# A change to a kernel

A Trainium2 kernel in raw Bass. Each change is traced through the code before it is run; then its result is given, and at the end why.

## The inputs

The reference program's inputs, by name, type and shape:

~~~text
x: float32 [16, 128, 256]
ctx_512: float32 [16, 128, 64]
L0_attn_conv_w: float32 [8192, 1, 4]
L0_attn_w_qkv: float32 [256, 8192]
L0_attn_w_z: float32 [256, 4096]
L0_attn_w_b: float32 [256, 32]
L0_attn_w_a: float32 [256, 32]
L0_attn_w_out: float32 [4096, 256]
L0_attn_dt_bias: float32 [32]
L0_attn_A_log: float32 [32]
L0_attn_norm_w: float32 [128]
L0_ffn_Wr: float32 [256, 7]
L0_ffn_br: float32 [7]
L0_ffn_gate_bias: float32 [7]
L0_ffn_Wup: float32 [7, 256, 256]
L0_ffn_bup: float32 [7, 256]
L0_ffn_Wgate: float32 [7, 256, 256]
L0_ffn_bgate: float32 [7, 256]
L0_ffn_Wdown: float32 [7, 256, 256]
L0_ffn_bdown: float32 [7, 256]
L0_ffn_Wsu: float32 [256, 256]
L0_ffn_bsu: float32 [256]
L0_ffn_Wsg: float32 [256, 256]
L0_ffn_bsg: float32 [256]
L0_ffn_Wsd: float32 [256, 256]
L0_ffn_bsd: float32 [256]
~~~

## The kernel

This version passes the check below. Parts that the changes do not touch are left out, as marked.

~~~python
import concourse.bass as bass
from concourse import mybir
from contextlib import ExitStack
B, S, H = 16, 128, 256
HV, HK = 32, 16
NSTEP = 4 * HK
LAG3, LAG4 = 8, 9
EARLY = 5
SLOTS = 9
RING = 12
NT = NSTEP + LAG4
NEG = -1.0e30
C_ONE, C_NW, C_M2, C_MQ, C_M1, C_PH, C_MH = 0, 1, 2, 3, 7, 9, 13
C_DG, C_NK, C_R2, C_SK, C_NQ, C_SS, C_RR, C_XS = 184, 24, 32, 144, 48, 96, 112, 128
C_DT, C_AL = 144, 176
W_KQ, W_V, W_Z = 0, 512, 1024
Q_BUP, Q_BGT, Q_WR, Q_BR, Q_GB, Q_W8, Q_MK = 0, 16, 32, 48, 56, 64, 72
Q_ST, Q_AG, Q_RS = 96, 192, 224
Q_MX, Q_RC, Q_XO = 256, 288, 320
Q_G, Q_BG, Q_F1, Q_F2, Q_T, Q_S, Q_P = 576, 608, 640, 672, 704, 736, 768
Q_ST2, Q_AG2, Q_RS2 = 832, 844, 848
XB, UB, SB = 4096, 16384, 17408
INV_OPS = 39
SEMS = """ld_x ld_small ld_kq ld_v ld_z ld_wo0 ld_wo1 ld_rows0 ld_rows1 ld_ctx ld_c st_rows st_out
# ... lines 25 to 32 left out
score smax exp w_tr wt_act wt_dve pv ot_sb o_tr att ln0 pow0 ln1 pow1
x2_tr x2_T gate_mm route route_exp p_tr p_T bias_mm y_bias
up u gate g_silu glu down y_exp""".split()
PE_ORDER = ("s0 s1 s2 ua0 T1 ua1 s3 s4 s5 r2 ub0 ub1 r0 n s6 s7 ga0 ga1 r3 w0 w1 gb0 r1 w2 w3 gb1 r4 w4 da0 v0 w5 w6 "
            "da1 t0 w7 db0 db1 v1").split()
ACT_ORDER = "s0 E1 ua0 s1 ua1 s2 r2 s3 ub0 s4 ub1 s5 r0 n s6 ga0 s7 ga1 r3 w0 w1 gb0 w2 w3 gb1 w4 e0 w5 w6 w7".split()
DVE_ORDER = "s0 s1 s2 X1 s3 s4 s5 r2 s6 s7 ga0 ga1 r1 w0 w1 gb0 w2 w3 gb1 r4 w4 da0 w5 w6 x0 da1 w7 db0 db1".split()
POOL_ORDER = "X1 n".split()
def mixed_steps(order):
    for b in range(B + 5):
        e0 = 2 * (b - 5)
        for step in order:
            kind, i = step[0], int(step[-1]) if step[-1].isdigit() else 0
            if kind in "swvetx" and b < B:
                yield kind, b, i
            elif kind in "VETX" and 0 <= b - 1 < B:
                yield kind.lower(), b - 1, i
            elif kind == "n" and b + 1 < B:
                yield kind, b + 1, 0
            elif step in ("r0", "r1") and 4 <= b <= B and b % 4 == 0:
                yield step, b // 4 - 1, 0
            elif step in ("r2", "r3", "r4") and 5 <= b <= B + 1 and b % 4 == 1:
                yield step, b // 4 - 1, 0
            elif kind in "ugd" and b >= 5:
                yield kind, e0 + (step[1] == "b"), i
        if b >= 5 and e0 % 8 == 6:
            yield "f", e0 // 8, 0
def decoder_layer(nc, x, ctx_kv, conv_w, w_qkv, w_z, w_b, w_a, w_out, dt_bias, a_log, norm_w,
                  wr, br, gate_bias, wup, bup, wgate, bgate, wdown, bdown, wsu, bsu, wsg, bsg, wsd, bsd,
                  out):
    f32 = mybir.dt.float32
    f32r = mybir.dt.float32r
    ALU = mybir.AluOpType
    ACT = mybir.ActivationFunctionType
    AX = mybir.AxisListType
    st = ExitStack()
    with st:
        width = {}
        def sb(name, *dims):
            n = 1
            for d in dims:
                n *= d
            t = st.enter_context(nc.sbuf_tensor(name, [128, n], f32))
            width[name] = n
            return t
        def at(t, off, dims, p0=0, pn=128):
            w = width[t.name]
            return bass.AP(t, p0 * w + off, [[w, pn]] + [list(d) for d in dims])
        PS = [st.enter_context(nc.psum_tensor(f"ps{i}", [128, 512], f32)) for i in range(8)]
        for i in range(8):
            width[PS[i].name] = 512
        def ps(i, off=0, dims=((1, 512),), p0=0, pn=128):
            return at(PS[i], off, dims, p0, pn)
        sem = {k: st.enter_context(nc.semaphore("s_" + k)) for k in SEMS}
        sem_e = [st.enter_context(nc.semaphore(f"s_ld_e{e8}")) for e8 in range(8)]
        ld_rows = [sem["ld_rows0"], sem["ld_rows1"]]
        ld_wo = [sem["ld_wo0"], sem["ld_wo1"]]
        scratch = nc.dram_tensor("decay_rows", [HV, B, S], f32).ap()
        x_scr = nc.dram_tensor("x_blocks", [2, 4, 32, 32, 32], f32).ap()
        tt_scr = nc.dram_tensor("tt_blocks", [2, 4, 32, 32, 32], f32).ap()
        tn_scr = nc.dram_tensor("tn_blocks", [2, 4, 32, 32, 32], f32).ap()
        Y = sb("Y", B, H)
        BP = sb("BP", SLOTS, 8, 2, 128)
        TTF = sb("TTF", 8, 128)
        TA = sb("TA", 8, 64)
        U1 = sb("U1", 8, 32)
        U2 = sb("U2", 8, 64)
        WO = sb("WO", 2, 2, 256)
        EB = sb("EB", 2, 2, 4, 128)
        A1 = sb("A1", 2, 4, 128)
        A2 = sb("A2", 2, 4, 128)
        SQ = sb("SQ", 4, 2, 128)
        Q2 = sb("Q2", 4, 128)
        SZ = sb("SZ", 2, 4, 2, 128)
        DL = sb("DL", 8, 128)
        X = sb("X", 32, 32)
        TI = sb("TI", 32, 32)
        TM = sb("TM", 1024)
        UT = sb("UT", 256)
        HJ = sb("HJ", B, HV)
        CW = sb("CW", 64, 4)
        IDN = sb("IDN", 128)
        TRI = sb("TRI", 128)
        SM = sb("SM", 208)
        with ExitStack() as first:
            def sbr(name, n, dt=f32r):
                t = first.enter_context(nc.sbuf_tensor(name, [128, n], dt))
                width[name] = n
                return t
            XH, XL = sbr("XH", 4096), sbr("XL", 4096)
            WH, WL = sbr("WH", 1536), sbr("WL", 1536)
            WR = sbr("WR", 1536, f32)
            VV = sbr("VV", 1024, f32)
        KB = sb("KB", 32, 128)
        SC = sb("SC", 32, 128)
        WT = sb("WT", 32, 128)
        full = [[1, 1024]]
        idn = at(IDN, 0, [[1, 128]])
        one = at(SM, C_ONE, [[1, 1]])
        pr8 = range(8)
        def q(off, dims, p0=0, pn=128):
            return at(A1, off, dims, p0, pn)
        def kq_buf(n):
            return A2 if n < 6 and n % 2 else A1
        def z_half(m, i):
            return at(SZ, (m % 2) * 1024 + i * 512, [[1, 512]])
        def slot(n, off, dims, p0=0, pn=128):
            return at(BP, (n % SLOTS) * 2048 + off, dims, p0, pn)
        def y_row(b):
            return at(Y, b * 256, [[1, 256]])
        def x2_buf(g):
            return (A2, SZ)[g % 2]
        def u_buf(idx, off, dims):
            return at(BP, UB + off, dims) if idx % 2 == 0 else at(DL, off, dims)
        def s_buf(idx, off, dims):
            return at(SQ, off, dims) if idx % 2 == 0 else at(BP, SB + off, dims)
        def we(e8, part):
            return XB + e8 * 1536 + part * 512
        with nc.Block() as block:
# ... lines 152 to 164 left out
                def load_kq(hk):
                    if hk:
                        sp.wait_ge(sem["lo_kq"], hk)
                    for i, c in enumerate((HK * 128 + hk * 128, hk * 128)):
                        sp.dma_start(at(WR, W_KQ + i * 128, [[256, 2], [1, 128]]),
                                     w_qkv[:, c:c + 128].rearrange("(k p) n -> p k n", p=128)).then_inc(sem["ld_kq"], 16)
                def load_v(hk):
                    c = 2 * HK * 128 + 2 * hk * 128
                    if hk:
                        sp.wait_ge(sem["lo_v"], hk)
                    sp.dma_start(at(WR, W_V, [[256, 2], [1, 256]]),
                                 w_qkv[:, c:c + 256].rearrange("(k p) n -> p k n", p=128)).then_inc(sem["ld_v"], 16)
                def load_z(hk):
                    if hk:
                        sp.wait_ge(sem["lo_z"], hk)
                    else:
                        sp.wait_ge(sem["ba_ps"], 2)
                    sp.dma_start(at(WR, W_Z, [[256, 2], [1, 256]]),
                                 w_z[:, hk * 256:hk * 256 + 256].rearrange("(k p) n -> p k n", p=128)).then_inc(sem["ld_z"], 16)
                def load_wo(hk):
                    if hk >= 2:
                        sp.wait_ge(sem["out_mm"], 2 * (4 * (hk - 2) + 3) + 2)
                    sp.dma_start(at(WO, (hk % 2) * 512, [[256, 2], [1, 256]]),
                                 w_out[hk * 256:hk * 256 + 256, :].rearrange("(v p) n -> p v n", p=128)).then_inc(ld_wo[hk % 2], 16)
                def store_x(n):
                    j, g = divmod(n, 4)
                    sp.wait_ge(sem["bp"], 2 * n + 2)
                    if j >= 2:
                        sp.wait_ge(sem["ld_xb"], 16 * (j - 1))
                    for c in range(4):
                        sp.dma_start(x_scr[j % 2, c, 8 * g:8 * g + 8].rearrange("i s t -> s i t"),
                                     slot(n, 32 * c, [[256, 8], [1, 32]], 32 * c, 32)).then_inc(sem["st_x"], 16)
                def load_x(j):
                    sp.wait_ge(sem["st_x"], 256 * (j + 1))
                    if j:
                        sp.wait_ge(sem["inv"], INV_OPS * j)
                    sp.dma_start(at(X, 0, full), x_scr[j % 2].rearrange("c i s t -> (c i) (s t)")).then_inc(sem["ld_xb"], 16)
                def store_t(j):
                    sp.wait_ge(sem["inv"], INV_OPS * (j + 1))
                    if j >= 2:
                        sp.wait_ge(sem["ld_tt"], 256 * (j - 1))
                    sp.dma_start(tt_scr[j % 2].rearrange("c i s t -> (c i) (s t)"), at(TI, 0, full)).then_inc(sem["st_t"], 16)
                    sp.wait_ge(sem["tn"], j + 1)
                    if j >= 2:
                        sp.wait_ge(sem["ld_ta"], 192 * (j - 1))
                    sp.dma_start(tn_scr[j % 2].rearrange("c i s t -> (c i) (s t)"), at(TM, 0, full)).then_inc(sem["st_tn"], 16)
                def load_ta(m):
                    j, g = divmod(m, 4)
                    if g == 0:
                        sp.wait_ge(sem["st_tn"], 16 * (j + 1))
                    if m:
                        sp.wait_ge(sem["u2"], m)
                    for c, off in enumerate((0, 32, 0)):
                        sp.dma_start(at(TA, off, [[64, 8], [1, 32]], 32 * c, 32),
                                     tn_scr[j % 2, c, 8 * g:8 * g + 8].rearrange("i s t -> s i t")).then_inc(sem["ld_ta"], 16)
                def load_tt(m):
                    j, g = divmod(m, 4)
                    if g == 0:
                        sp.wait_ge(sem["st_t"], 16 * (j + 1))
                    if m:
                        sp.wait_ge(sem["d_mm"], 2 * m)
                    else:
                        sp.wait_ge(sem["zeros"], 1)
                    for c in range(4):
                        sp.dma_start(at(TTF, 32 * c, [[128, 8], [1, 32]], 32 * c, 32),
                                     tt_scr[j % 2, c, 8 * g:8 * g + 8].rearrange("i s t -> s i t")).then_inc(sem["ld_tt"], 16)
                def load_rows(n):
                    hk, g = divmod(n, 4)
                    if n >= 2:
                        sp.wait_ge(sem["bp"], 2 * (n - 2) + 2)
                    for v in range(2):
                        h = 2 * hk + v
                        sp.dma_start(at(EB, (n % 2) * 1024 + v * 512, [[1, 512]]),
                                     scratch[h:h + 1, 4 * g:4 * g + 4, :].rearrange("o b t -> o (b t)").broadcast_to([128, 512])
                                     ).then_inc(ld_rows[n % 2], 16)
# ... lines 240 to 302 left out
            def _(pool):
                cst = sem["cst"]
                def select(ap, pattern, base, cm, fill, op, then):
                    pool.wait_ge(cst, then - 1)
                    pool.affine_select(out=ap, in_=ap, compare_op=op, fill=fill, base=base, pattern=pattern,
                                       channel_multiplier=cm).then_inc(cst, 1)
                def split_lo(name, off, j):
                    pool.wait_ge(sem["hi_" + name], j + 1)
                    pool.tensor_tensor(at(WL, off, [[1, 512]]), at(WR, off, [[1, 512]]), at(WH, off, [[1, 512]]).bitcast(f32),
                                       ALU.subtract).then_inc(sem["lo_" + name], 1)
                def scale_wo(hk):
                    w = at(WO, (hk % 2) * 512, [[1, 512]])
                    pool.wait_ge(ld_wo[hk % 2], 16 * (hk // 2 + 1))
                    if hk == 0:
                        pool.wait_ge(sem["ld_small"], 96)
                    pool.tensor_scalar(w, w, at(SM, C_NW, [[1, 1]]), 1.0, ALU.mult, ALU.mult).then_inc(sem["wo_scaled"], 1)
# ... lines 319 to 331 left out
                def block_keys(b):
                    pool.wait_ge(sem["x1_T"], 2 * b + 2)
                    if b >= 2:
                        pool.wait_ge(sem["score"], 8 * (b - 1))
                    elif b == 0:
                        pool.wait_ge(sem["d_mm"], 2 * NSTEP)
                        pool.wait_ge(sem["cc"], 5)
                    for hf in range(2):
                        pool.tensor_tensor(at(KB, (b % 2) * 1024 + hf * 512, [[128, 4], [1, 128]]),
                                           at(X, 512 + (b % 2) * 256 + hf * 128, [[0, 4], [1, 128]]),
                                           q(Q_MK, [[1, 4], [0, 128]]), ALU.mult).then_inc(sem["kb"], 1)
# ... lines 343 to 424 left out
                        pool.wait_ge(sem["ld_ctx"], 16)
                        pool.tensor_copy(at(EB, 0, [[9, 128], [1, 8]]), at(TI, 0, [[8, 128], [1, 8]])).then_inc(sem["cc"], 1)
                        block_keys(0)
                for kind, a, i in mixed_steps(POOL_ORDER):
                    if kind == "n":
                        block_keys(a)
                    elif kind == "x":
# ... lines 432 to 440 left out
            def _(act):
                def split_hi(name, off, j):
                    act.wait_ge(sem["ld_" + name], (32 if name == "kq" else 16) * (j + 1))
                    if j and name == "kq":
                        act.wait_ge(sem["kq_proj"], 8 * j)
                    if j and name == "v":
                        act.wait_ge(sem["v_proj"], 8 * j)
                    if j and name == "z":
                        act.wait_ge(sem["z_mm"], 8 * j)
                    act.activation(at(WH, off, [[1, 512]]), at(WR, off, [[1, 512]]), ACT.Copy).then_inc(sem["hi_" + name], 1)
                def kq_tap3(n):
                    back = n - 2 if n < 6 else n - 1
                    if back >= 0:
                        act.wait_ge(sem["kq_mm"], 2 * back + 2)
                        act.wait_ge(sem["sq"], back + 1)
                    if n == 0:
                        act.wait_ge(sem["ld_small"], 96)
                    for i, tile in enumerate((HK + n // 4, n // 4)):
                        act.wait_ge(sem["kq_proj"], 2 * n + 1 + i)
                        act.activation(at(kq_buf(n), i * 512, [[1, 512]]), ps(i), ACT.Copy,
                                       scale=at(CW, tile * 4 + 3, [[1, 1]])).then_inc(sem["kq_tap3"], 1)
                def decay_exp(n):
                    act.wait_ge(sem["dec"], 2 * n + 2)
                    act.activation(at(EB, (n % 2) * 1024, full), at(EB, (n % 2) * 1024, full), ACT.Exp).then_inc(sem["dec_exp"], 1)
                def x1_T(b):
                    act.wait_ge(sem["x1_tr"], b + 1)
                    if b >= 2:
                        act.wait_ge(sem["score"], 8 * (b - 1))
                    if b == 0:
                        act.wait_ge(sem["inv"], INV_OPS * HK)
                    act.activation(at(X, (b % 2) * 256, [[1, 256]]), ps(4, 0, [[1, 256]]), ACT.Copy,
                                   scale=8.0 ** -0.5).then_inc(sem["x1_T"], 1)
                    if b >= 2:
                        act.wait_ge(sem["kb"], 2 * (b - 1))
                    act.activation(at(X, 512 + (b % 2) * 256, [[1, 256]]), ps(4, 256, [[1, 256]]), ACT.Copy).then_inc(sem["x1_T"], 1)
                for i in range(8):
                    act.wait_ge(sem["x_raw"], i + 1)
                    act.activation(at(XH, i * 512, [[1, 512]]), at(BP, i * 512, [[1, 512]]), ACT.Copy).then_inc(sem["x_hi"], 1)
                split_hi("kq", W_KQ, 0)
                kq_tap3(0)
# ... lines 481 to 488 left out
                for n in range(NT):
# ... lines 490 to 505 left out
                    if s3:
                        act.wait_ge(sem["t64"], m + 1)
                        act.activation(at(TA, 0, [[64, 8], [1, 32]], 32, 32), ps(6, 256, [[1, 256]], 32, 32),
                                       ACT.Copy).then_inc(sem["t64_sb"], 1)
                    if sv:
                        if vn:
# ... lines 512 to 536 left out
                            act.activation(at(DL, i * 512, [[1, 512]]), ps(4 + i), ACT.Copy).then_inc(sem["on_T"], 1)
                    if s1:
                        act.wait_ge(sem["r2"], n + 1)
                        for b in range(4):
                            act.wait_ge(sem["kq_mm"], 2 * n + 1 + b // 2)
                            act.activation(at(SQ, b * 256, [[1, 256]]), ps(2 + b // 2, (b % 2) * 256, [[1, 256]]), ACT.Copy,
                                           scale=at(SM, C_R2 + b, [[1, 1]])).then_inc(sem["kqs"], 1)
                    if s3:
                        if s4:
                            act.wait_ge(sem["out_mm"], 2 * k + 2)
                        for i in range(2):
                            act.wait_ge(sem["d_mm"], 2 * m + 1 + i)
                            act.activation(at(DL, i * 512, [[1, 512]]), ps(4 + i), ACT.Copy).then_inc(sem["delta"], 1)
                    if sv:
                        act.wait_ge(sem["v_conv"], 6 * vn + 6)
                        act.activation(at(A2, 0, full), at(A2, 0, full), ACT.Silu).then_inc(sem["v_silu"], 1)
                    if EARLY <= n and n + 1 < NSTEP:
# ... lines 554 to 571 left out
                    if m == NSTEP - 1:
                        act.wait_ge(sem["ld_ctx"], 16)
                        act.wait_ge(sem["o_mm"], 2 * (NSTEP - 7) + 2)
                        for g in range(4):
                            act.activation(at(BP, 8 * g, [[32, 128], [1, 8]]), at(TI, 0, [[8, 128], [1, 8]]),
                                           ACT.Copy).then_inc(sem["ctx_rep"], 1)
                        x1_T(0)
                for kind, a, i in mixed_steps(ACT_ORDER):
                    if kind == "s":
                        act.wait_ge(sem["smax"], 8 * a + i + 1)
                        if a:
                            act.wait_ge(sem["w_tr"], 8 * (a - 1) + i + 1)
                        for h in range(4):
                            t = act.activation(at(SC, i * 512 + h * 128, [[1, 128]]), ps(5 + i % 3, h * 128, [[1, 128]]),
                                               ACT.Exp, bias=q(Q_MX + 4 * i + h, [[1, 1]]))
                        t.then_inc(sem["exp"], 1)
                    elif kind == "w" and i % 2:
                        act.wait_ge(sem["w_tr"], 8 * a + i + 1)
                        if a:
                            act.wait_ge(sem["pv"], 2 * (a - 1) + i // 4 + 1)
                        act.activation(at(WT, i * 512, [[1, 512]]), ps(5 + i % 3), ACT.Copy).then_inc(sem["wt_act"], 1)
                    elif kind == "n":
                        x1_T(a)
                    elif kind == "e":
                        act.wait_ge(sem["pv"], 2 * a + i + 1)
                        act.activation(at(TTF, i * 512, [[1, 512]]), ps(4), ACT.Copy).then_inc(sem["ot_sb"], 1)
                    elif kind == "r0":
                        for kt in range(2):
                            act.wait_ge(sem["x2_tr"], 2 * a + kt + 1)
                            if a >= 2:
                                act.wait_ge(sem["up"], 16 * (a - 1))
                            act.activation(at(x2_buf(a), kt * 512, [[1, 512]]), ps(2 + kt), ACT.Copy).then_inc(sem["x2_T"], 1)
                    elif kind == "r2":
                        act.wait_ge(sem["route"], 22 * a + 19)
                        act.activation(q(Q_T, [[8, 4], [1, 7]]), q(Q_G, [[8, 4], [1, 7]]), ACT.Exp).then_inc(sem["route_exp"], 1)
                    elif kind == "r3":
                        act.wait_ge(sem["p_tr"], a + 1)
                        if a:
                            act.wait_ge(sem["bias_mm"], 2 * a)
                        act.activation(at(U2, 0, [[1, 512]], 0, 8), ps(2, 0, [[1, 512]], 0, 8), ACT.Copy).then_inc(sem["p_T"], 1)
                    elif kind == "u":
                        act.wait_ge(sem["up"], 2 * a + i + 1)
                        if a >= 2:
                            act.wait_ge(sem["glu"], 2 * (a - 2) + 2)
                        if a == 0:
                            act.wait_ge(sem["bias_T"], 1)
                        act.activation(u_buf(a, i * 512, [[1, 512]]), ps(i), ACT.Identity,
                                       bias=q(Q_BUP + 8 * i + a % 8, [[1, 1]])).then_inc(sem["u"], 1)
# ... lines 620 to 626 left out
            def _(dve):
                def tap(name, n, buf, tiles, s):
                    for i, tile in enumerate(tiles):
                        acc = at(buf, i * 512 + s, [[128, 4], [1, 128 - s]])
                        if s == 1:
                            dve.wait_ge(sem[name + "_tap3"], 2 * n + 1 + i)
                        else:
                            dve.wait_ge(sem[name + "_conv"], 6 * n + 2 * (s - 2) + i + 1)
                        dve.scalar_tensor_tensor(acc, ps(i, 0, [[128, 4], [1, 128 - s]]), at(CW, tile * 4 + 3 - s, [[1, 1]]), acc,
                                                 ALU.mult, ALU.add).then_inc(sem[name + "_conv"], 1)
                def kq_tap(n, s):
                    tap("kq", n, kq_buf(n), (HK + n // 4, n // 4), s)
                def v_tap(n, s):
                    tap("v", n, A2, (32 + 2 * (n // 4), 33 + 2 * (n // 4)), s)
# ... lines 641 to 711 left out
                def pump(room):
                    nonlocal spare
                    spare = min(spare, 0.0) + room * rate
                    while spare > 0 and under_way:
                        cost = next(under_way[0], 0)
                        if cost == 0:
                            under_way.pop(0)
                        spare -= cost
                def norm_x1(g):
                    dve.wait_ge(sem["y_add"], 2 * (NSTEP - 4 + g) + 2)
# ... lines 722 to 733 left out
                def apply_x1(g):
                    dve.wait_ge(sem["ln_pow"], g + 1)
                    for b in range(4 * g, 4 * g + 4):
                        dve.tensor_scalar(y_row(b), y_row(b), q(Q_AG + 2 * b, [[1, 1]]), q(Q_RS + b, [[1, 1]]),
                                          ALU.subtract, ALU.mult).then_inc(sem["x1"], 1)
                def norm_rows(b, stats, aggr, rs, ln, power):
                    dve.bn_stats(q(stats, [[1, 6]]), y_row(b)).then_inc(ln, 1)
                    dve.wait_ge(ln, 4 * b + 1)
                    dve.bn_aggr(q(aggr, [[1, 2]]), q(stats, [[1, 6]])).then_inc(ln, 1)
                    dve.wait_ge(ln, 4 * b + 2)
                    dve.tensor_scalar(q(rs, [[1, 1]]), q(aggr + 1, [[1, 1]]), 1e-5, None, ALU.add).then_inc(ln, 1)
                    dve.wait_ge(power, b + 1)
                    dve.tensor_scalar(y_row(b), y_row(b), q(aggr, [[1, 1]]), q(rs, [[1, 1]]), ALU.subtract,
                                      ALU.mult).then_inc(ln, 1)
# ... lines 748 to 796 left out
                for n in range(NT):
# ... lines 798 to 848 left out
                            dve.wait_ge(sem["kqs"], 4 * n)
                        dve.reciprocal(at(SM, C_R2, [[1, 4]]), at(SM, C_NK, [[1, 4]])).then_inc(sem["r2"], 1)
# ... lines 851 to 864 left out
                                dve.wait_ge(sem["y_add"], 2 * (k - 4) + 1 + i)
                            dve.tensor_tensor(yo, yo, ps(7 - i), ALU.add).then_inc(sem["y_add"], 1)
                    if s1:
                        dve.wait_ge(sem["kqs"], 4 * n + 4)
# ... lines 869 to 888 left out
                    if m == NSTEP - 1:
                        dve.wait_ge(sem["bias_tr"], 1)
                        dve.tensor_copy(q(0, [[1, 32]]), ps(3, 0, [[1, 32]])).then_inc(sem["bias_T"], 1)
                rt = sem["route"]
                def r(off):
                    return q(off, [[8, 4], [1, 7]])
                def rb(off):
                    return q(off, [[1, 4], [0, 7]])
                def top(f, c):
                    dve.wait_ge(rt, c)
                    dve.tensor_reduce(q(Q_S, [[1, 4]]), r(Q_BG), AX.X, ALU.max).then_inc(rt, 1)
                    dve.wait_ge(rt, c + 1)
                    dve.tensor_tensor(r(Q_T), r(Q_BG), rb(Q_S), ALU.is_equal).then_inc(rt, 1)
                    dve.wait_ge(rt, c + 2)
                    dve.tensor_tensor(r(Q_T), r(Q_T), q(Q_W8, [[0, 4], [1, 7]]), ALU.mult).then_inc(rt, 1)
                    dve.wait_ge(rt, c + 3)
                    dve.tensor_reduce(q(Q_S, [[1, 4]]), r(Q_T), AX.X, ALU.max).then_inc(rt, 1)
                    dve.wait_ge(rt, c + 4)
                    dve.tensor_tensor(r(f), r(Q_T), rb(Q_S), ALU.is_equal).then_inc(rt, 1)
                    dve.wait_ge(rt, c + 5)
                    dve.scalar_tensor_tensor(r(Q_BG), r(f), NEG, r(Q_BG), ALU.mult, ALU.add).then_inc(rt, 1)
                for kind, a, i in mixed_steps(DVE_ORDER):
                    if kind == "s":
                        dve.wait_ge(sem["score"], 8 * a + i + 1)
                        if a:
                            dve.wait_ge(sem["exp"], 8 * (a - 1) + i + 1)
                        dve.tensor_reduce(q(Q_MX + 4 * i, [[1, 4]]), ps(5 + i % 3, 0, [[128, 4], [1, 128]]), AX.X, ALU.max,
                                          negate=True).then_inc(sem["smax"], 1)
                    elif kind == "w" and i % 2 == 0:
                        dve.wait_ge(sem["w_tr"], 8 * a + i + 1)
                        if a:
                            dve.wait_ge(sem["pv"], 2 * (a - 1) + i // 4 + 1)
                        dve.tensor_copy(at(WT, i * 512, [[1, 512]]), ps(5 + i % 3)).then_inc(sem["wt_dve"], 1)
                    elif kind == "x":
                        att, rc = sem["att"], Q_RC + 16 * i
                        dve.wait_ge(sem["o_tr"], 2 * a + i + 1)
                        dve.reciprocal(q(rc, [[4, 4], [1, 4]]), ps(4, 8, [[32, 4], [128, 4]])).then_inc(att, 1)
                        dve.wait_ge(att, 5 * a + 2 * i + 1)
                        dve.tensor_tensor(q(Q_XO + 128 * i, [[32, 4], [8, 4], [1, 8]]), ps(4, 0, [[32, 4], [128, 4], [1, 8]]),
                                          q(rc, [[4, 4], [1, 4], [0, 8]]), ALU.mult).then_inc(att, 1)
                        if i:
                            dve.wait_ge(att, 5 * a + 4)
                            dve.tensor_tensor(y_row(a), y_row(a), q(Q_XO, [[1, 256]]), ALU.add).then_inc(att, 1)
                            dve.wait_ge(att, 5 * a + 5)
                            norm_rows(a, Q_ST2, Q_AG2, Q_RS2, sem["ln0"], sem["pow0"])
                    elif kind == "r1":
# ... lines 935 to 949 left out
                        dve.wait_ge(rt, c + 17)
                        dve.tensor_reduce(q(Q_S, [[1, 4]]), r(Q_G), AX.X, ALU.max).then_inc(rt, 1)
                        dve.wait_ge(rt, c + 18)
                        dve.tensor_tensor(r(Q_G), r(Q_G), rb(Q_S), ALU.subtract).then_inc(rt, 1)
                    elif kind == "r2":
                        c = 22 * a + 19
                        dve.wait_ge(sem["route_exp"], a + 1)
                        dve.tensor_reduce(q(Q_S, [[1, 4]]), r(Q_T), AX.X, ALU.add).then_inc(rt, 1)
                        dve.wait_ge(rt, c + 1)
                        dve.reciprocal(q(Q_S, [[1, 4]]), q(Q_S, [[1, 4]])).then_inc(rt, 1)
# ... lines 960 to 989 left out
            def _(pe):
                def three(out, sa, sb_, ma, mb, kt):
                    pe.matmul(out, sa, ma, start=(kt == 0), stop=False)
                    pe.matmul(out, sa, mb, start=False, stop=False)
                    return pe.matmul(out, sb_, ma, start=False, stop=(kt == 1))
                def proj(bank, off, g):
                    for kt in range(2):
                        w, xo = off + kt * 256, kt * 2048 + g * 512
                        t = three(ps(bank), at(WH, w, [[1, 128]]), at(WL, w, [[1, 128]]), at(XH, xo, [[1, 512]]),
                                  at(XL, xo, [[1, 512]]), kt)
                    return t
                def kq_proj(n):
# ... lines 1002 to 1006 left out
                    for i in range(2):
                        if vn >= 0:
                            pe.wait_ge(sem["v_conv"], 6 * vn + 5 + i)
                        elif n:
                            pe.wait_ge(sem["kq_conv"], 6 * (n - 1) + 5 + i)
# ... lines 1012 to 1015 left out
                def q_norms(n):
                    pe.wait_ge(sem["sq"], n + 1)
                    pe.wait_ge(sem["kqs"], 4 * n + 4)
                    for b in range(4):
                        t = pe.matmul(ps(3, b, [[1, 1]]), at(Q2, b * 128, [[1, 128]]), one, start=True, stop=True)
                    t.then_inc(sem["nq_mm"], 1)
                def x1_tr(b):
                    pe.wait_ge(sem["x1"], b + 1)
                    if b >= 2:
                        pe.wait_ge(sem["att"], 5 * (b - 2) + 4)
                    elif b:
                        pe.wait_ge(sem["on_T"], 2 * NSTEP - 1)
                    else:
                        pe.wait_ge(sem["delta"], 2 * NSTEP - 1)
                    for kt in range(2):
                        pe.transpose(ps(4, kt * 128, [[1, 128]]), at(Y, b * 256 + kt * 128, [[1, 128]]), idn)
                    if b == 0:
                        pe.wait_ge(sem["ctx_rep"], 4)
                    for hf in range(2):
                        t = pe.transpose(ps(4, 256 + hf * 128, [[1, 128]]), at(BP, b * 256 + hf * 128, [[1, 128]]), idn)
                    t.then_inc(sem["x1_tr"], 1)
                pe.wait_ge(sem["ld_x"], 16)
                pe.wait_ge(sem["cst"], 2)
                for kt in range(2):
                    for g in range(4):
# ... lines 1041 to 1060 left out
                for n in range(NT):
# ... lines 1062 to 1111 left out
                                pe.wait_ge(sem["v_conv"], 6 * (vn - 1) + 5 + i)
# ... lines 1113 to 1125 left out
                                pe.wait_ge(sem["kqs"], 4 * (n - 1) + 2 + b)
# ... lines 1127 to 1146 left out
                                pe.wait_ge(sem["x1_T"], 2)
# ... lines 1148 to 1153 left out
                            pe.wait_ge(sem["on_T"], 2 * k + 1 + i)
# ... lines 1155 to 1165 left out
                    if s3:
                        pe.wait_ge(sem["tt128_sb"], m + 1)
                        for i in range(2):
                            if s4:
                                pe.wait_ge(sem["on_T"], 2 * k + 1 + i)
                            else:
                                pe.wait_ge(sem["z_silu"], 2 * m + 1 + i)
# ... lines 1173 to 1180 left out
                    if s3:
                        pe.wait_ge(sem["delta"], 2 * m + 2)
                        for i in range(2):
                            if s4:
                                pe.wait_ge(sem["y_add"], 2 * k + 2 - i)
                            elif i:
                                pe.wait_ge(sem["u2_sb"], m + 1)
# ... lines 1188 to 1201 left out
                    if m == NSTEP - 1:
                        pe.wait_ge(sem["ld_c"], 144)
                        pe.wait_ge(sem["kqs"], 4 * NSTEP)
                        for c in range(4):
                            t = pe.transpose(ps(3, c * 8, [[1, 8]]), at(TM, 256 + 128 * c, [[1, 128]], 0, 8), at(IDN, 0, [[1, 8]], 0, 8))
                        t.then_inc(sem["bias_tr"], 1)
                        x1_tr(0)
                free = {0: (sem["v_conv"], 6 * NSTEP - 1), 1: (sem["v_conv"], 6 * NSTEP),
                        2: (sem["kqs"], 4 * NSTEP - 2), 3: (sem["bias_T"], 1)}
                for kind, a, i in mixed_steps(PE_ORDER):
                    if kind == "s":
                        row = 32 * (i % 4)
                        if i == 0:
                            pe.wait_ge(sem["kb"], 2 * a + 2)
                            if a:
                                pe.wait_ge(sem["wt_dve"], 4 * a)
                                pe.wait_ge(sem["wt_act"], 4 * a)
                            else:
                                pe.wait_ge(sem["on_T"], 2 * NSTEP)
                                pe.wait_ge(sem["y_add"], 2 * NSTEP)
                        elif i == 3:
                            pe.wait_ge(sem["exp"], 8 * a + 3)
                        elif i == 6:
                            pe.wait_ge(sem["exp"], 8 * a + 5)
                        pe.matmul(ps(5 + i % 3), at(X, (a % 2) * 256 + (i // 4) * 128, [[1, 128]], row, 32),
                                  at(KB, (a % 2) * 1024 + (i // 4) * 512, [[1, 512]], row, 32),
                                  start=True, stop=True).then_inc(sem["score"], 1)
                    elif kind == "w":
                        pe.wait_ge(sem["exp"], 8 * a + i + 1)
                        if i < 3:
                            pe.wait_ge(sem["exp"], 8 * a + (7, 8, 6)[i])
                        elif i % 2:
                            pe.wait_ge(sem["wt_dve"], 4 * a + (i - 3) // 2 + 1)
                        else:
                            pe.wait_ge(sem["wt_act"], 4 * a + (i - 4) // 2 + 1)
                        for h in range(4):
                            t = pe.transpose(ps(5 + i % 3, h * 128, [[1, 128]]), at(SC, i * 512 + h * 128, [[1, 128]]), idn)
                        t.then_inc(sem["w_tr"], 1)
                    elif kind == "v":
                        if i:
                            pe.wait_ge(sem["att"], 5 * a + 2)
                        elif a + 1 < B:
                            pe.wait_ge(sem["x1_T"], 2 * (a + 1) + 2)
                        else:
                            pe.wait_ge(sem["att"], 5 * (a - 1) + 4)
                        if a == 0 and i == 0:
                            pe.wait_ge(sem["cc"], 7)
                        pe.wait_ge(sem["wt_act"], 4 * a + 2 * i + 2)
                        pe.wait_ge(sem["wt_dve"], 4 * a + 2 * i + 2)
                        for r in range(4):
                            t = pe.matmul(ps(4, 0, [[1, 512]], 32 * r, 32), at(EB, a * 72 + (4 * i + r) * 9, [[1, 32]]),
                                          at(WT, (4 * i + r) * 512, [[1, 512]]), start=True, stop=True)
                        t.then_inc(sem["pv"], 1)
                    elif kind == "t":
                        pe.wait_ge(sem["ot_sb"], 2 * a + i + 1)
                        for h in range(4):
                            t = pe.transpose(ps(4, h * 128, [[1, 128]]), at(TTF, i * 512 + h * 128, [[1, 128]]), idn)
                        t.then_inc(sem["o_tr"], 1)
                    elif kind == "n":
                        x1_tr(a)
                    elif kind == "r0":
                        pe.wait_ge(sem["ln0"], 16 * a + 16)
                        for kt in range(2):
                            pe.wait_ge(*free[2 + kt])
                            for b in range(4):
                                t = pe.transpose(ps(2 + kt, b * 128, [[1, 128]]), at(Y, (4 * a + b) * 256 + kt * 128, [[1, 128]]), idn)
                            t.then_inc(sem["x2_tr"], 1)
                            free[2 + kt] = sem["x2_T"], 2 * a + kt + 1
                    elif kind == "r1":
                        pe.wait_ge(sem["x2_T"], 2 * a + 2)
                        pe.wait_ge(*free[1])
                        for b in range(4):
                            for kt in range(2):
# ... lines 1275 to 1278 left out
                    elif kind == "r3":
                        pe.wait_ge(sem["route"], 22 * a + 22)
                        pe.wait_ge(*free[2])
                        for b in range(4):
                            t = pe.transpose(ps(2, b * 128, [[1, 128]], 0, 8), q(Q_P + 32 * (a % 2) + 8 * b, [[1, 8]]), idn)
                        t.then_inc(sem["p_tr"], 1)
                        free[2] = sem["p_T"], a + 1
                    elif kind == "r4":
                        pe.wait_ge(sem["p_T"], a + 1)
                        for j in range(2):
                            pe.wait_ge(*free[2 + j])
                            for b in range(2):
                                t = pe.matmul(ps(2 + j, b * 256, [[1, 256]]), at(U2, (2 * j + b) * 128, [[1, 128]], 0, 8),
# ... lines 1292 to 1294 left out
                    elif kind == "u":
                        g, e8 = divmod(a, 8)
                        pe.wait_ge(sem["x2_T"], 2 * g + 2)
                        pe.wait_ge(sem_e[e8], 48)
                        pe.wait_ge(*free[i])
                        for kt in range(2):
                            t = pe.matmul(ps(i), at(BP, we(e8, 0) + kt * 256 + i * 128, [[1, 128]]), at(x2_buf(g), kt * 512, [[1, 512]]),
# ... lines 1302 to 1321 left out
_INS = ['x', 'ctx_512', 'L0_attn_conv_w', 'L0_attn_w_qkv', 'L0_attn_w_z', 'L0_attn_w_b', 'L0_attn_w_a',
# ... lines 1323 to 1325 left out
def kernel(**inputs):
# ... lines 1327 to 1332 left out
    for name in _INS:
        a = _np.ascontiguousarray(inputs[name])
        arrays[f"in_{name}_dram"] = a
        args.append(nc.dram_tensor(f"in_{name}_dram", a.shape, _mybir.dt.from_np(a.dtype), kind="ExternalInput").ap())
    args.append(nc.dram_tensor("out_0_dram", (16, 128, 256), _mybir.dt.float32, kind="ExternalOutput").ap())
# ... lines 1338 to 1341 left out
~~~

## The check

Each version is built for the chip and then run in the instruction-level simulator with its race detector on. The run must end, and the outputs must be finite and agree with the reference within bounds. A version can fail by a data race, a semaphore race, a deadlock, NaN or inf, wrong values, a read of memory that it has not written, or a refusal by the build. The simulator fills memory that was never written with NaN and refuses most reads of bytes that still belong to an earlier tile. The race detector takes semaphore waits and drains, with what follows from them, as order. Queue order serves between TensorE's matmuls and transposes, except in the row-tile case below; on another engine it does not order a compute instruction's write after an earlier compute instruction's read, whatever the distance. It also counts as data races, when nothing orders them, two engines on one PSUM bank and 32-partition quadrant, reads included; two matmuls from different row tiles of one tiling mode into one bank and quadrant; and two Pool instructions in which different Q7 cores both read or both write the same 16 partitions, the cores being counted from each operand's start partition. A wait on an engine's compute instruction covers its earlier compute instructions. Most reads of SBUF or PSUM bytes last written under another tensor's name are refused, padding included.

## Change 1, to the kernel above

~~~diff
--- before.py
+++ after.py
@@ -33,18 +33,23 @@
 score smax exp w_tr wt_act wt_dve pv ot_sb o_tr att ln0 pow0 ln1 pow1
 x2_tr x2_T gate_mm route route_exp p_tr p_T bias_mm y_bias
 up u gate g_silu glu down y_exp""".split()
-PE_ORDER = ("s0 s1 s2 ua0 T1 ua1 s3 s4 s5 r2 ub0 ub1 r0 n s6 s7 ga0 ga1 r3 w0 w1 gb0 r1 w2 w3 gb1 r4 w4 da0 v0 w5 w6 "
-            "da1 t0 w7 db0 db1 v1").split()
-ACT_ORDER = "s0 E1 ua0 s1 ua1 s2 r2 s3 ub0 s4 ub1 s5 r0 n s6 ga0 s7 ga1 r3 w0 w1 gb0 w2 w3 gb1 w4 e0 w5 w6 w7".split()
-DVE_ORDER = "s0 s1 s2 X1 s3 s4 s5 r2 s6 s7 ga0 ga1 r1 w0 w1 gb0 w2 w3 gb1 r4 w4 da0 w5 w6 x0 da1 w7 db0 db1".split()
-POOL_ORDER = "X1 n".split()
-def mixed_steps(order):
+RAMP = 5
+RAMP_PE = "s0 s1 s2 W6 W7 s3 s4 s5 n V1 w0 w1 T1 s6 s7 w2 w3 v0 w4 t0 w5"
+RAMP_ACT = "s0 s1 W7 s2 n s3 s4 w1 s5 s6 w3 s7 w5"
+RAMP_DVE = "s0 s1 s2 W6 s3 s4 s5 E1 w0 s6 X1 s7 w2 w4 e0 x0"
+PE_ORDER = ("s0 s1 s2 V1 ua0 ua1 s3 s4 s5 T1 r2 ub0 ub1 r0 s6 s7 n ga0 ga1 r3 w0 w1 gb0 r1 w2 w3 gb1 r4 w4 da0 v0 w5 w6 "
+            "da1 t0 w7 db0 db1")
+ACT_ORDER = "s0 ua0 s1 ua1 s2 r2 s3 ub0 s4 ub1 s5 r0 n s6 ga0 s7 ga1 r3 w1 gb0 w3 gb1 w5 w7"
+DVE_ORDER = "s0 s1 s2 E1 s3 s4 s5 X1 r2 s6 s7 ga0 ga1 r1 w0 gb0 w2 gb1 r4 w4 da0 e0 w6 da1 x0 db0 db1"
+def mixed_steps(ramp, order):
     for b in range(B + 5):
         e0 = 2 * (b - 5)
-        for step in order:
+        for step in (ramp + " w6 w7" * (b == RAMP - 1) if b < RAMP else order).split():
             kind, i = step[0], int(step[-1]) if step[-1].isdigit() else 0
             if kind in "swvetx" and b < B:
                 yield kind, b, i
+            elif kind == "W" and b:
+                yield "w", b - 1, i
             elif kind in "VETX" and 0 <= b - 1 < B:
                 yield kind.lower(), b - 1, i
             elif kind == "n" and b + 1 < B:
@@ -57,6 +62,12 @@
                 yield kind, e0 + (step[1] == "b"), i
         if b >= 5 and e0 % 8 == 6:
             yield "f", e0 // 8, 0
+def s_bank(b, i):
+    return (5, 6, 7, 1, 2, 3)[i % 6] if b < RAMP else 5 + i % 3
+def w_bank(b, i):
+    return (7, 1, 2, 3, 5, 6, 7, 1)[i] if b < RAMP else 5 + i % 3
+def t_bank(b):
+    return 0 if 1 <= b <= RAMP else 4
 def decoder_layer(nc, x, ctx_kv, conv_w, w_qkv, w_z, w_b, w_a, w_out, dt_bias, a_log, norm_w,
                   wr, br, gate_bias, wup, bup, wgate, bgate, wdown, bdown, wsu, bsu, wsg, bsg, wsd, bsd,
                   out):
@@ -425,7 +436,7 @@
                         pool.wait_ge(sem["ld_ctx"], 16)
                         pool.tensor_copy(at(EB, 0, [[9, 128], [1, 8]]), at(TI, 0, [[8, 128], [1, 8]])).then_inc(sem["cc"], 1)
                         block_keys(0)
-                for kind, a, i in mixed_steps(POOL_ORDER):
+                for kind, a, i in mixed_steps("X1 n", "X1 n"):
                     if kind == "n":
                         block_keys(a)
                     elif kind == "x":
@@ -468,11 +479,11 @@
                         act.wait_ge(sem["score"], 8 * (b - 1))
                     if b == 0:
                         act.wait_ge(sem["inv"], INV_OPS * HK)
-                    act.activation(at(X, (b % 2) * 256, [[1, 256]]), ps(4, 0, [[1, 256]]), ACT.Copy,
+                    act.activation(at(X, (b % 2) * 256, [[1, 256]]), ps(t_bank(b), 0, [[1, 256]]), ACT.Copy,
                                    scale=8.0 ** -0.5).then_inc(sem["x1_T"], 1)
                     if b >= 2:
                         act.wait_ge(sem["kb"], 2 * (b - 1))
-                    act.activation(at(X, 512 + (b % 2) * 256, [[1, 256]]), ps(4, 256, [[1, 256]]), ACT.Copy).then_inc(sem["x1_T"], 1)
+                    act.activation(at(X, 512 + (b % 2) * 256, [[1, 256]]), ps(t_bank(b), 256, [[1, 256]]), ACT.Copy).then_inc(sem["x1_T"], 1)
                 for i in range(8):
                     act.wait_ge(sem["x_raw"], i + 1)
                     act.activation(at(XH, i * 512, [[1, 512]]), at(BP, i * 512, [[1, 512]]), ACT.Copy).then_inc(sem["x_hi"], 1)
@@ -576,25 +587,22 @@
                             act.activation(at(BP, 8 * g, [[32, 128], [1, 8]]), at(TI, 0, [[8, 128], [1, 8]]),
                                            ACT.Copy).then_inc(sem["ctx_rep"], 1)
                         x1_T(0)
-                for kind, a, i in mixed_steps(ACT_ORDER):
+                for kind, a, i in mixed_steps(RAMP_ACT, ACT_ORDER):
                     if kind == "s":
                         act.wait_ge(sem["smax"], 8 * a + i + 1)
                         if a:
                             act.wait_ge(sem["w_tr"], 8 * (a - 1) + i + 1)
                         for h in range(4):
-                            t = act.activation(at(SC, i * 512 + h * 128, [[1, 128]]), ps(5 + i % 3, h * 128, [[1, 128]]),
+                            t = act.activation(at(SC, i * 512 + h * 128, [[1, 128]]), ps(s_bank(a, i), h * 128, [[1, 128]]),
                                                ACT.Exp, bias=q(Q_MX + 4 * i + h, [[1, 1]]))
                         t.then_inc(sem["exp"], 1)
                     elif kind == "w" and i % 2:
                         act.wait_ge(sem["w_tr"], 8 * a + i + 1)
                         if a:
                             act.wait_ge(sem["pv"], 2 * (a - 1) + i // 4 + 1)
-                        act.activation(at(WT, i * 512, [[1, 512]]), ps(5 + i % 3), ACT.Copy).then_inc(sem["wt_act"], 1)
+                        act.activation(at(WT, i * 512, [[1, 512]]), ps(w_bank(a, i)), ACT.Copy).then_inc(sem["wt_act"], 1)
                     elif kind == "n":
                         x1_T(a)
-                    elif kind == "e":
-                        act.wait_ge(sem["pv"], 2 * a + i + 1)
-                        act.activation(at(TTF, i * 512, [[1, 512]]), ps(4), ACT.Copy).then_inc(sem["ot_sb"], 1)
                     elif kind == "r0":
                         for kt in range(2):
                             act.wait_ge(sem["x2_tr"], 2 * a + kt + 1)
@@ -907,18 +915,21 @@
                     dve.tensor_tensor(r(f), r(Q_T), rb(Q_S), ALU.is_equal).then_inc(rt, 1)
                     dve.wait_ge(rt, c + 5)
                     dve.scalar_tensor_tensor(r(Q_BG), r(f), NEG, r(Q_BG), ALU.mult, ALU.add).then_inc(rt, 1)
-                for kind, a, i in mixed_steps(DVE_ORDER):
+                for kind, a, i in mixed_steps(RAMP_DVE, DVE_ORDER):
                     if kind == "s":
                         dve.wait_ge(sem["score"], 8 * a + i + 1)
                         if a:
                             dve.wait_ge(sem["exp"], 8 * (a - 1) + i + 1)
-                        dve.tensor_reduce(q(Q_MX + 4 * i, [[1, 4]]), ps(5 + i % 3, 0, [[128, 4], [1, 128]]), AX.X, ALU.max,
+                        dve.tensor_reduce(q(Q_MX + 4 * i, [[1, 4]]), ps(s_bank(a, i), 0, [[128, 4], [1, 128]]), AX.X, ALU.max,
                                           negate=True).then_inc(sem["smax"], 1)
                     elif kind == "w" and i % 2 == 0:
                         dve.wait_ge(sem["w_tr"], 8 * a + i + 1)
                         if a:
                             dve.wait_ge(sem["pv"], 2 * (a - 1) + i // 4 + 1)
-                        dve.tensor_copy(at(WT, i * 512, [[1, 512]]), ps(5 + i % 3)).then_inc(sem["wt_dve"], 1)
+                        dve.tensor_copy(at(WT, i * 512, [[1, 512]]), ps(w_bank(a, i))).then_inc(sem["wt_dve"], 1)
+                    elif kind == "e":
+                        dve.wait_ge(sem["pv"], 2 * a + i + 1)
+                        dve.tensor_copy(at(TTF, i * 512, [[1, 512]]), ps(4)).then_inc(sem["ot_sb"], 1)
                     elif kind == "x":
                         att, rc = sem["att"], Q_RC + 16 * i
                         dve.wait_ge(sem["o_tr"], 2 * a + i + 1)
@@ -1019,21 +1030,24 @@
                     for b in range(4):
                         t = pe.matmul(ps(3, b, [[1, 1]]), at(Q2, b * 128, [[1, 128]]), one, start=True, stop=True)
                     t.then_inc(sem["nq_mm"], 1)
+                free = {0: (sem["v_conv"], 6 * NSTEP - 1), 1: (sem["v_conv"], 6 * NSTEP),
+                        2: (sem["kqs"], 4 * NSTEP - 2), 3: (sem["bias_T"], 1), 4: (sem["on_T"], 2 * NSTEP - 1),
+                        5: (sem["on_T"], 2 * NSTEP), 6: (sem["y_add"], 2 * NSTEP), 7: (sem["y_add"], 2 * NSTEP)}
                 def x1_tr(b):
+                    bank = t_bank(b)
                     pe.wait_ge(sem["x1"], b + 1)
-                    if b >= 2:
-                        pe.wait_ge(sem["att"], 5 * (b - 2) + 4)
-                    elif b:
-                        pe.wait_ge(sem["on_T"], 2 * NSTEP - 1)
+                    if b:
+                        pe.wait_ge(*free[bank])
                     else:
                         pe.wait_ge(sem["delta"], 2 * NSTEP - 1)
                     for kt in range(2):
-                        pe.transpose(ps(4, kt * 128, [[1, 128]]), at(Y, b * 256 + kt * 128, [[1, 128]]), idn)
+                        pe.transpose(ps(bank, kt * 128, [[1, 128]]), at(Y, b * 256 + kt * 128, [[1, 128]]), idn)
                     if b == 0:
                         pe.wait_ge(sem["ctx_rep"], 4)
                     for hf in range(2):
-                        t = pe.transpose(ps(4, 256 + hf * 128, [[1, 128]]), at(BP, b * 256 + hf * 128, [[1, 128]]), idn)
+                        t = pe.transpose(ps(bank, 256 + hf * 128, [[1, 128]]), at(BP, b * 256 + hf * 128, [[1, 128]]), idn)
                     t.then_inc(sem["x1_tr"], 1)
+                    free[bank] = sem["x1_T"], 2 * b + 2
                 pe.wait_ge(sem["ld_x"], 16)
                 pe.wait_ge(sem["cst"], 2)
                 for kt in range(2):
@@ -1206,44 +1220,28 @@
                             t = pe.transpose(ps(3, c * 8, [[1, 8]]), at(TM, 256 + 128 * c, [[1, 128]], 0, 8), at(IDN, 0, [[1, 8]], 0, 8))
                         t.then_inc(sem["bias_tr"], 1)
                         x1_tr(0)
-                free = {0: (sem["v_conv"], 6 * NSTEP - 1), 1: (sem["v_conv"], 6 * NSTEP),
-                        2: (sem["kqs"], 4 * NSTEP - 2), 3: (sem["bias_T"], 1)}
-                for kind, a, i in mixed_steps(PE_ORDER):
+                for kind, a, i in mixed_steps(RAMP_PE, PE_ORDER):
                     if kind == "s":
                         row = 32 * (i % 4)
                         if i == 0:
                             pe.wait_ge(sem["kb"], 2 * a + 2)
-                            if a:
-                                pe.wait_ge(sem["wt_dve"], 4 * a)
-                                pe.wait_ge(sem["wt_act"], 4 * a)
-                            else:
-                                pe.wait_ge(sem["on_T"], 2 * NSTEP)
-                                pe.wait_ge(sem["y_add"], 2 * NSTEP)
-                        elif i == 3:
-                            pe.wait_ge(sem["exp"], 8 * a + 3)
-                        elif i == 6:
-                            pe.wait_ge(sem["exp"], 8 * a + 5)
-                        pe.matmul(ps(5 + i % 3), at(X, (a % 2) * 256 + (i // 4) * 128, [[1, 128]], row, 32),
+                        if i % 3 == 0:
+                            for j in range(i, min(i + 3, 8)):
+                                pe.wait_ge(*free[s_bank(a, j)])
+                        pe.matmul(ps(s_bank(a, i)), at(X, (a % 2) * 256 + (i // 4) * 128, [[1, 128]], row, 32),
                                   at(KB, (a % 2) * 1024 + (i // 4) * 512, [[1, 512]], row, 32),
                                   start=True, stop=True).then_inc(sem["score"], 1)
+                        free[s_bank(a, i)] = sem["exp"], 8 * a + i + 1
                     elif kind == "w":
+                        bank = w_bank(a, i)
                         pe.wait_ge(sem["exp"], 8 * a + i + 1)
-                        if i < 3:
-                            pe.wait_ge(sem["exp"], 8 * a + (7, 8, 6)[i])
-                        elif i % 2:
-                            pe.wait_ge(sem["wt_dve"], 4 * a + (i - 3) // 2 + 1)
-                        else:
-                            pe.wait_ge(sem["wt_act"], 4 * a + (i - 4) // 2 + 1)
+                        pe.wait_ge(*free[bank])
                         for h in range(4):
-                            t = pe.transpose(ps(5 + i % 3, h * 128, [[1, 128]]), at(SC, i * 512 + h * 128, [[1, 128]]), idn)
+                            t = pe.transpose(ps(bank, h * 128, [[1, 128]]), at(SC, i * 512 + h * 128, [[1, 128]]), idn)
                         t.then_inc(sem["w_tr"], 1)
+                        free[bank] = sem["wt_act" if i % 2 else "wt_dve"], 4 * a + i // 2 + 1
                     elif kind == "v":
-                        if i:
-                            pe.wait_ge(sem["att"], 5 * a + 2)
-                        elif a + 1 < B:
-                            pe.wait_ge(sem["x1_T"], 2 * (a + 1) + 2)
-                        else:
-                            pe.wait_ge(sem["att"], 5 * (a - 1) + 4)
+                        pe.wait_ge(*free[4])
                         if a == 0 and i == 0:
                             pe.wait_ge(sem["cc"], 7)
                         pe.wait_ge(sem["wt_act"], 4 * a + 2 * i + 2)
@@ -1257,6 +1255,7 @@
                         for h in range(4):
                             t = pe.transpose(ps(4, h * 128, [[1, 128]]), at(TTF, i * 512 + h * 128, [[1, 128]]), idn)
                         t.then_inc(sem["o_tr"], 1)
+                        free[4] = sem["att"], 5 * a + 2 * i + 2
                     elif kind == "n":
                         x1_tr(a)
                     elif kind == "r0":
~~~

### Trace

1. Hunks in order.
 - `mixed_steps` takes `ramp, order`. It uses the ramp for `b < RAMP` (RAMP = 5, so b = 0..4) and the old kind of list after that. A new `W` step yields `"w", b - 1, i`. ` w6 w7` is appended at b = 4.
 - `s_bank`, `w_bank` and `t_bank` choose PSUM banks. In the ramp, s uses 5,6,7,1,2,3,5,6 and w uses 7,1,2,3,5,6,7,1. `t_bank` is 0 for b = 1..5 and 4 otherwise.
 - Pool: passes `"X1 n"` for both lists.
 - ACT: `x1_T` reads `t_bank(b)`; s and w read the new banks; the `e` copy is removed.
 - DVE: s and w read the new banks; the `e` copy (bank 4 to TTF, `ot_sb`) is added.
 - PE: `free` moves up and covers all eight banks; the s, w, v, t and n waits go through it.

2. DVE `e`: `dve.tensor_copy(at(TTF, i * 512, [[1, 512]]), ps(4))` is an fp32 copy from PSUM to SBUF on VectorE, which may read PSUM. It waits `pv` >= 2a+i+1, and the v matmuls come after PE's earlier reads of TTF on the PE queue. The next reader waits `ot_sb`. The operand is legal and ordered.

3. Initial bank hand-over, b = 0. `x1_tr(0)` runs inside the PE loop, after `free` is defined, and sets `free[4] = x1_T, 2`. `v0` of a = 0 therefore waits `x1_T` >= 2, which is the second ACT read of bank 4. Banks 5, 6 and 7 wait `on_T` 2*NSTEP and `y_add` 2*NSTEP, as the removed lines did. Bank 1 waits `v_conv` 6*NSTEP, bank 2 waits `kqs` 4*NSTEP-2 and bank 3 waits `bias_T` 1. Bank 0, for `x1_tr(1)`, waits `v_conv` 6*NSTEP-1. Nothing is open here.

4. First trip, b = 0. `W6`, `W7`, `V1` and `T1` yield nothing, because `b` is zero and `0 <= b - 1` is false.
 - PE: s0..s5 on 5,6,7,1,2,3, none needing `exp`. After them `free` holds exp 1..6 for those banks. Then n (`x1_tr(1)`).
 - PE w0 on bank 7 waits exp 1 and `free[7]` = exp 3. w1 on bank 1 waits exp 2 and exp 4.
 - ACT runs s0 s1 s2 n s3 s4 before w1, so exp 5 is reached before ACT needs `w_tr` >= 2. PE can supply that.
 - PE s6, s7 wait `free[5]` = exp 1 and `free[6]` = exp 2. w2 waits exp 5 and w3 waits exp 6; ACT does s5 and s6 before its w3.
 - v0 waits `wt_act` 2 and `wt_dve` 2. DVE does w0, s6, s7, w2 in that order, so both come.
 - w4 on bank 5 waits exp 7. t0 waits `ot_sb` 1, and DVE reaches e0 after w4. w5 on bank 6 waits exp 8; ACT does s7 before w5.
 The trip drains, leaving `free[5]` = `wt_dve` 3, `free[6]` = `wt_act` 3, `free[7]` = `wt_dve` 1, `free[1]` = `wt_act` 1. w_tr stands at 6.

5. Second trip, b = 1, PE: s0 s1 s2 W6 W7. s0 has i % 3 == 0, so it waits `free[5]`, `free[6]`, `free[7]`, all met. `s_bank(1, 2)` = (5,6,7,1,2,3)[2] = 7. After s2 the line `free[s_bank(a, i)] = sem["exp"], 8 * a + i + 1` sets `free[7]` = exp 11.

6. PE W6 of b = 1 is ("w", 0, 6). `w_bank(0, 6)` is entry 6 of (7,1,2,3,5,6,7,1), which is 7. It waits `exp` >= 7, met, and then `pe.wait_ge(*free[bank])`, which is exp 11. Who raises exp to 11? Only the ACT s step with a = 1, i = 2, since `t.then_inc(sem["exp"], 1)` runs once per s step: 8 from a = 0, then s0 = 9, s1 = 10, s2 = 11.

7. Can ACT reach that s2? RAMP_ACT at b = 1 is "s0 s1 W7 s2 ...". s0 waits `smax` 9 and `w_tr` 1; s1 waits `smax` 10 and `w_tr` 2. Both pass, so exp = 10. Next is W7 = ("w", 0, 7), where `act.wait_ge(sem["w_tr"], 8 * a + i + 1)` is w_tr >= 8. w_tr is 6, and PE adds the 7th in W6 and the 8th in W7. PE is held at W6 for exp 11. ACT is held before s2, which would give exp 11.

8. Might another instruction break the ring? `exp` has only the ACT s branch as incrementer in the printed lines, and `w_tr` only the PE w branch; both branches are printed whole. The Trainium skill describes ScalarE's queue as strict FIFO, and TensorE's as pulling only LDWEIGHTS ahead, with matmuls in program order. Neither W6's transpose nor s2 can pass the wait in front of it. DVE completes s2 (`smax` 11) and then waits w_tr 7 for its own W6, so it helps nobody. The ring is closed on every schedule.

9. Remaining places, briefly. At b = 4 the ramp is used, and none of the ramp strings contains `r0` or `r1`. The unchanged condition `4 <= b <= B and b % 4 == 0` needs b = 4 to give a = 0. So group 0's `r0` and `r1` are never yielded. At b = 5 PE's `ua0` waits `x2_T` >= 2, while ACT's first `r0` is now at b = 8, behind ACT's own `ua0` of b = 5, which waits `up` >= 1. That is a second ring, met later than the first.

10. The appended ` w6 w7` at b = 4 reaches Pool too, where the printed branches are for n and x; the rest of that loop is left out. On ACT w6 and on DVE w7 fall through the parity tests, which is the intended split.

11. Weighing. Trip b = 0 shows no unordered access on its PSUM banks, since every reuse goes through a `free` entry naming the reader. The first fault met is at b = 1: PE's W6 waits for exp 11, ACT's W7 precedes the s2 that would raise it, and W7 waits for PE. It is certain. The missing `r0` is a second certain stall behind it. The forecast is a deadlock.

Verdict before the run: it deadlocks (chance of passing: 2 in 100).

### Result

The version deadlocked.

~~~text
DeadlockException: Deadlock detected!
simulate(): machine quiescent with 16 timeline(s) still parked — deadlock:
  Core 0: PE waits for ACT, ACT waits for PE.
  Core 0: PE is stuck at I-28513 (Matmult, kernel.py:1240): s_exp (Sem202) is 10 and must be >= 11. ACT I-7796 (Activation, kernel.py:596) would add 1, but comes 5 instructions after I-7790, where ACT is stuck; 117 more instructions would add to it.
  Core 0: ACT is stuck at I-7790 (Activation, kernel.py:603): s_w_tr (Sem203) is 6 and must be >= 8. PE I-28516 (Matmult, kernel.py:1240) would add 1, but comes 3 instructions after I-28513, where PE is stuck; 121 more instructions would add to it.
  Core 0: DVE is stuck at I-14569 (TensorCopy, kernel.py:929): s_w_tr (Sem203) is 6 a
~~~

## Trying a fix

Steps 5-8 found it: PE's I-28513 is W6 on bank 7, wanting `s_exp` 11 at 10; ACT's I-7790 is W7, wanting `s_w_tr` 8 at 6. W6 needs a bank outside s0-s2, and `RAMP` 4 restores step 9's `r0` and `r1`. The message's DVE line is cut.

~~~diff
--- before.py
+++ after.py
@@ -34,5 +34,5 @@
 x2_tr x2_T gate_mm route route_exp p_tr p_T bias_mm y_bias
 up u gate g_silu glu down y_exp""".split()
-RAMP = 5
+RAMP = 4
 RAMP_PE = "s0 s1 s2 W6 W7 s3 s4 s5 n V1 w0 w1 T1 s6 s7 w2 w3 v0 w4 t0 w5"
 RAMP_ACT = "s0 s1 W7 s2 n s3 s4 w1 s5 s6 w3 s7 w5"
@@ -66,5 +66,5 @@
     return (5, 6, 7, 1, 2, 3)[i % 6] if b < RAMP else 5 + i % 3
 def w_bank(b, i):
-    return (7, 1, 2, 3, 5, 6, 7, 1)[i] if b < RAMP else 5 + i % 3
+    return (7, 1, 2, 3, 5, 6, 2, 1)[i] if b < RAMP else 5 + i % 3
 def t_bank(b):
     return 0 if 1 <= b <= RAMP else 4
~~~

W6 now waits only for the previous w2's copy from bank 2, which DVE has finished, so W7 follows and ACT reaches s2. s3 then waits for both copies. With the ramp ending after b = 3, trip 4 yields `r0` and `r1` from the ordinary lists, after X1. The ring traces closed. The remaining risk is an earlier reader of banks 0 to 3 in left-out lines, or a left-out expert step in the reordered lists. A pass is likely. Chance of passing: 80 in 100.

The patched version passed the check.

The run confirms that the two edits together pass the check; neither was run alone, and nothing was run on a chip. The patch cures both stalls. It gives up the ramp in trip 4, whose s and w steps return to banks 5 to 7; listing `r0` and `r1` in the ramp would be another place to try. The forecast's "waits only" is false: W6 also waits exp 7, already met. "The ring traces closed" is wrong in step 8's sense of closed: the patch opens the ring. "W6 needs a bank outside s0-s2" says too much: with bank 7 kept and ACT's W7 moved behind s2, ACT would raise exp to 11 before it waits for W7 (not run).

## Why change 1 failed

A wait can be met only if what raises its semaphore does not itself depend on that wait, directly or through the waits in front of it on its own queue. The rule comes from the code's waits plus the Trainium skill: ScalarE's queue is strict FIFO and TensorE's matmuls stay in program order. In the first kernel no w of an earlier batch stood among the next batch's s steps.

A chip would hang on the same semaphores (not run).

The trace in hindsight. The trace's forecast was right, and steps 5 to 7 decided it.

Step 1 is false in "the s, w, v, t and n waits go through it": t still waits `ot_sb` and only sets `free[4]`. Step 11 is false in "every reuse goes through a `free` entry": in trip b = 0, t0 overwrites bank 4 behind `ot_sb` >= 1.

Step 9's second ring is real by the code, though no run met it: the first stall hid it. The patched version lacks it, since with `RAMP` at 4 trip 4 takes the ordinary lists, which hold r0 and r1. Pool's part in step 10 rested on left-out lines.

To carry over. When steps are reordered or banks are reassigned, check for each step that whatever it waits for, the release of its bank included, is still issued, and that no wait in front of the releasing instruction on its engine depends on that step, directly or through other engines.
